# A change to a kernel

A Trainium2 kernel in raw Bass. Each change is traced through the code before it is run; then its result is given, and at the end why.

## The inputs

From the reference program:

~~~python
kernel_name = 'mk_prb_d2_jaxref_r8_4517a7'
~~~

The reference program's inputs, by name, type and shape:

~~~text
L0_attn_h: float32 [16, 256, 128]
L0_attn_Wqvk: float32 [128, 384]
L0_attn_Wo: float32 [128, 128]
L0_ffn_router_w: float32 [8, 128]
L0_ffn_router_b: float32 [8]
L0_ffn_W: float32 [8, 128, 256]
L0_ffn_V: float32 [8, 128, 256]
L0_ffn_W_out: float32 [8, 256, 128]
L1_attn_Wq: float32 [8, 16, 16]
L1_attn_Wk: float32 [8, 16, 16]
L1_attn_Wv: float32 [8, 16, 16]
L1_attn_W1: float32 [128, 128]
L1_attn_W2: float32 [128, 128]
L1_attn_gn_w: float32 [128]
L1_attn_gn_b: float32 [128]
L1_ffn_Wr: float32 [128, 8]
L1_ffn_br: float32 [8]
L1_ffn_W1: float32 [8, 128, 512]
L1_ffn_b1: float32 [8, 512]
L1_ffn_W2: float32 [8, 512, 128]
L1_ffn_b2: float32 [8, 128]
~~~

## The kernel

This version passes the check below. Parts that the changes do not touch are left out, as marked.

~~~python
from contextlib import ExitStack
import concourse.bass as bass
from concourse import mybir
F32 = mybir.dt.float32
F32R = mybir.dt.float32r
BF16 = mybir.dt.bfloat16
U32 = mybir.dt.uint32
ALU = mybir.AluOpType
ACT = mybir.ActivationFunctionType
AX = mybir.AxisListType
ds = bass.ds
P = 128
B, S, D = 16, 256, 128
N = B * S
NT = N // P
# ... lines 16 to 43 left out
def build(nc, a, out):
    ctx = ExitStack()
    with ctx:
# ... lines 47 to 65 left out
        before = sb("before", [P, P], BF16)
# ... lines 67 to 239 left out
        def num(g): return g[0] * RING + g[1]
# ... lines 241 to 243 left out
        def known(g): return isinstance(g[0], int)
# ... lines 245 to 259 left out
        def past(g, n):
            return not known(g) or num(g) >= n
        def due(g, after):
            if (g[1] - after) % 2 or not past(g, after) or known(g) and num(g) - after >= 2 * B:
                return None
            return div(plus(g, -after), 2)
        def within(g, total):
            return not known(g) or num(g) < total
# ... lines 268 to 270 left out
        def known_block(j): return j if isinstance(j, int) else None
# ... lines 272 to 286 left out
        def filled(b, v, each):
            return b // 4 * each if isinstance(b, int) else (b - v) * (each // 4)
        def more(b, k):
            return not isinstance(b, int) or b + k < B
# ... lines 291 to 299 left out
        EARLY, LATE = slice(0, NT * 3 // 4), slice(NT * 3 // 4, NT)
# ... lines 301 to 310 left out
        def ahead_of_all(g): return known(g) and num(g) == 1
# ... lines 312 to 317 left out
        def _(sp):
# ... lines 319 to 346 left out
            def keep0(b, v):
                if more(b, 3):
                    keep_xn(b + 3, (v + 3) % 4)
                if isinstance(b, int) and b - (B - 4) in (0, 1):
# ... lines 351 to 377 left out
            def bring_back(b, u):
                for place in range(2):
                    sp.wait_ge(o_moved[place], b * 16 + 16)
                if not isinstance(b, int) or b >= 2:
# ... lines 382 to 512 left out
        def _(pool):
# ... lines 514 to 580 left out
            for c, y in enumerate((xn, y_more)):
                nc.gpsimd.tensor_tensor(y[:, LATE, :], y[:, LATE, :], pick_p[:, c, LATE].unsqueeze(2).broadcast_to([P, NT // 4, D]), ALU.mult)\
                    .then_inc(mixed, 1)
            pool.wait_ge(mixed, 2)
            nc.gpsimd.tensor_tensor(xn[:, LATE, :], xn[:, LATE, :], y_more[:, LATE, :], ALU.add).then_inc(mixed, 1)
# ... lines 586 to 600 left out
            def step(b, u, e):
                if not isinstance(b, int) or b == 3:
                    pool.wait_ge(pv1_done, b * 2 + 2)
                    values(b + 2, u % 2)
                if more(b, -1) and (not isinstance(b, int) or b >= 1):
# ... lines 606 to 651 left out
        def _(act):
# ... lines 653 to 664 left out
            def parts0(b, v):
# ... lines 666 to 676 left out
                if not isinstance(b, int) or b >= 1:
                    middle_parts(b - 1, (v - 1) % 4)
            deviation(0, 0)
            deviation(1, 1)
            turn_x(0, 0)
            turn_x(1, 1)
            deviation(2, 2)
            run_sequences(act, parts0, peel=4)
            middle_parts(B - 1, 3)
            def negate_max(g):
                act.wait_ge(mtr_done, num(g) + 1)
                if past(g, 4):
                    act.wait_ge(mrow_in[at(g, 4)], div(g, 4) * 16)
                nc.scalar.activation(m_neg[:, at(g, 4), :], ps_m, ACT.Copy, scale=-1.0).then_inc(mneg_done, 1)
            def put_attention(b, u, src):
                act.wait_ge(wo_mm, b + 1)
                if not isinstance(b, int) or b >= 2:
                    act.wait_ge(x_attn, b - 1)
                nc.scalar.activation(at_ring[:, u, :, :].rearrange("p t c -> p (t c)"), src, ACT.Copy).then_inc(at_put, 1)
            def evacuate(g):
                act.wait_ge(pv_done, num(g) + 1)
                if past(g, 4):
                    act.wait_ge(o_moved[at(g, 4) // 2], div(g, 4) * 16)
                nc.scalar.activation(o_ring[:, at(g, 4), :], ps_o, ACT.Copy).then_inc(o_evac, 1)
            wait_kept(act, 1)
            act.wait_ge(qk_lo, B + CREDIT)
            for n in range(2):
                negate_max((0, n))
            def slot(g, late=False):
                if within(plus(g, 2), G0):
                    negate_max(plus(g, 2))
                act.wait_ge(st_done, num(g) + 1)
                if past(g, 2):
                    act.wait_ge(pv_done, num(g) - 1)
                nc.scalar.activation(probs[:, at(g, 2), :, :], ps[:, 3:6, :], ACT.Exp, scale=float(D) ** -0.5)\
                  .then_inc(exp_done, 1)
                if past(g, 1):
                    evacuate(plus(g, -1))
                if known(g) and num(g) == 1:
                    act.wait_ge(pick_d, 1)
                    nc.scalar.activation(r_s[:, 1, 0, :], r_s[:, 0, 0, :], ACT.Exp).then_inc(pick_e, 1)
                if g[1] % GPB0 == 2 and past(g, 14):
                    put_attention(div(plus(g, -14), GPB0), 1 - g[1] // GPB0 % 2, ps_at)
            def middle():
                for c in range(SLOTS // 512):
                    act.wait_ge(xgt_mm, c + 1)
                    nc.scalar.activation(xgT[:, c * 512:(c + 1) * 512], ps[:, c, :], ACT.Copy).then_inc(xgt_put, 1)
                for e in range(E):
                    act.wait_ge(up_mm, e + 1)
                    if e >= 1:
                        act.wait_ge(gate_s, e)
                    nc.scalar.activation(act_s[:, :, :].rearrange("p c t -> p (c t)"), ps[:, 2 + e % 2, :], ACT.Sigmoid)\
                      .then_inc(sig_done, 1)
                    if e >= 1:
                        put_down(e - 1)
                put_down(E - 1)
            def put_down(e):
                act.wait_ge(down_mm, e + 1)
                nc.scalar.activation(y_sb[:, 2 * e:2 * e + 2, :].rearrange("p c d -> p (c d)"), ps[:, 4 + e % 2, 0:2 * D], ACT.Copy)\
                  .then_inc(y_put, 1)
            run_slots(act, G0, slot, middle, peel=2)
            def deviation1(n, tiles):
                act.wait_ge(var_ready, B + n)
                nc.scalar.activation(std[:, tiles], var[:, tiles], ACT.Sqrt).then_inc(std_ready, 1)
            deviation1(1, EARLY)
            evacuate((0, G0 - 1))
            def middle_parts1(b, v):
                act.wait_ge(qk1_res, b + 1 + CREDIT)
                nc.scalar.activation(qk1_p[:, v, :, 1, :], qk1_rest[:, v % 2, :, :], ACT.Copy).then_inc(qk1_mid, 1)
            def normalise(b, u):
                if not isinstance(b, int) or b >= 7:
                    act.wait_ge(rstd_ready, B + 4)
                t = b * TB + 1
                nc.scalar.activation(xn1_ring[:, u, 1, :], x[:, ds(t, 1), :].rearrange("p o c -> p (o c)"), ACT.Identity,
                                     bias=shift[:, ds(t, 1)], scale=rstd[:, ds(t, 1)]).then_inc(xn_second, 1)
            def high_x(b, v):
                act.wait_ge(tr_done, B + b + 1)
                act.wait_ge(p1_mm, b + 1)
                act.wait_ge(kept[v], filled(b, v, 16) + 16 * B // 4)
                nc.scalar.activation(r32(xr[:, v, 0, :]), ps_t1(v % 2), ACT.Copy).then_inc(xh_put, 1)
            def parts(b, v):
# ... lines 758 to 763 stand in the diff
                if more(b, 2):
                    high_x(b + 2, (v + 2) % 4)
                if more(b, 3):
                    act.wait_ge(tr_done, B + b + 2)
                    normalise(b + 3, 1 - u)
                if not isinstance(b, int) or b >= 1:
                    middle_parts1(b - 1, (v - 1) % 4)
            act.wait_ge(rstd_ready, B + 2)
            act.wait_ge(pv_done, G0)
            normalise(0, 0)
            normalise(1, 1)
            high_x(0, 0)
            normalise(2, 0)
            high_x(1, 1)
# ... lines 778 to 784 stand in the diff
                    put_attention(LATE_OUT[b], LATE_OUT[b] % 2, ps_t1((b + 1) % 2))
            run_sequences(act, step1, peel=4)
            middle_parts1(B - 1, 3)
            def hidden_unit(j, m):
                n = j * UNITS + m
                act.wait_ge(h_mm, n + 1)
                if known_block(j) != 0 or m >= 4:
                    act.wait_ge(f_hi, n - 3)
                    act.wait_ge(f_lo[m % 2], j * (UNITS // 2) + m // 2 - 1)
                nc.scalar.activation(f[:, m % 4, :], ps[:, m % 4, :], ACT.Relu, bias=b1[:, m:m + 1]).then_inc(f_done, 1)
            def put_heads(g):
                heads = ps_r1.rearrange("p (t h r) -> p t h r", t=TB, h=GH)[:, :, :, 0:HD1]
                if known(g) and num(g) == 0:
                    for v in range(4):
                        act.wait_ge(qk1_stored[v], 16 * (B // 4 + 1))
                act.wait_ge(turned1, num(g) + 1)
                if past(g, 8):
                    act.wait_ge(z_a, div(g, 2) - 3)
                nc.scalar.activation(ret[:, g[1] // 2 % 4, :, g[1] % 2 * GH * HD1:(g[1] % 2 + 1) * GH * HD1]
                                     .rearrange("p t (h d) -> p t h d", h=GH),
                                     heads, ACT.Copy)
                u = g[1] // 2 % 2
                if past(g, 4):
                    act.wait_ge(ss_done, div(g, 2) - 1)
                nc.scalar.activation(sq[:, u, :, g[1] % 2 * GH * HD1:(g[1] % 2 + 1) * GH * HD1]
                                     .rearrange("p t (h d) -> p t h d", h=GH), heads, ACT.Square).then_inc(ret_put, 1)
            def evacuate1(g):
                act.wait_ge(pv1_done, num(g) + 1)
                if past(g, 2):
                    act.wait_ge(turned1, num(g) - 1)
                nc.scalar.activation(o1_ring[:, at(g, 2), :], ps_o1, ACT.Copy).then_inc(o1_evac, 1)
            act.wait_ge(lg1_put, B + CREDIT)
            def slot(g, late=False):
                u = at(g, 2)
                if known(g) and num(g) == 1:
                    for v in range(3):
                        act.wait_ge(kept[v], 2 * 16 * B // 4)
                    act.wait_ge(qk1_lo, B + CREDIT)
                b = due(g, 5)
                if b is not None:
                    act.wait_ge(ss_done, b + 1)
                    if past(g, 9):
                        act.wait_ge(rden_done, B + b - 1)
                    nc.scalar.activation(sd1[:, half_ring(g, 5), :, :], ss1[:, half_ring(g, 5), :, :], ACT.Sqrt,
                                         bias=eps[:, 0:1], scale=1.0 / HD1).then_inc(sd_done, 1)
                if within(g, G1):
                    act.wait_ge(s1_done, num(g) + 1)
                    if past(g, 2):
                        act.wait_ge(pv1_done, num(g) - 1)
                    nc.scalar.activation(sc[:, u, 2, :], ps_sc(u, 2), ACT.Copy).then_inc(copied, 1)
                if past(g, 1) and within(plus(g, -1), G1):
                    evacuate1(plus(g, -1))
                if known(g) and num(g) == 1:
                    act.wait_ge(pick_d, 2)
                    nc.scalar.activation(p1_x[:, 1, :, :], p1_x[:, 0, :, :], ACT.Exp).then_inc(pick_e, 1)
                b = due(g, 8)
                if b is not None:
                    act.wait_ge(wo_mm, B + b + 1)
                    if past(g, 12):
                        act.wait_ge(x_attn, B + b - 1)
                    nc.scalar.activation(at1_ring[:, half_ring(g, 8), :, :].rearrange("p t c -> p (t c)"), ps_at1, ACT.Copy).then_inc(at_put, 1)
                if known(g) and num(g) == GATES:
                    act.wait_ge(gt_mm, 1)
                    nc.scalar.activation(gT[:, :], ps_at1, ACT.Copy).then_inc(gt_put, 1)
                if past(g, 2) and within(plus(g, -2), G1):
                    put_heads(plus(g, -2))
                b = due(g, 7)
                if b is not None:
                    act.wait_ge(zt_mm, b + 1)
                    if past(g, 11):
                        act.wait_ge(wo_mm, B + b - 1)
                    nc.scalar.activation(zT[:, half_ring(g, 7), :], ps_zt, ACT.Copy).then_inc(zt_put, 1)
                if g[1] % 4 == 2 and within(g, G1):
                    e, v = div(g, 4), g[1] // 4 % 2
                    act.wait_ge(raw_in[v], div(g, RING) * 16 + 16)
                    nc.scalar.activation(r32(w1_h[:, ds(e, 1), :].rearrange("p o f -> p (o f)")), w_raw[:, v, :], ACT.Copy).then_inc(w1_hi, 1)
                if known(g) and 0 <= num(g) - G1 - 2 < AHEAD:
                    hidden_unit(0, num(g) - G1 - 2)
            run_slots(act, G1, slot, tail=TAIL1)
            def body(j):
# ... lines 865 to 868 left out
        def _(dve):
# ... lines 870 to 890 left out
            def parts0(b, v):
                if not isinstance(b, int) or b >= 1:
# ... lines 893 to 896 left out
                if isinstance(b, int) and b in (0, 3):
# ... lines 898 to 900 left out
                if more(b, 3):
# ... lines 902 to 904 left out
                    if not isinstance(b, int) or b >= 1:
# ... lines 906 to 910 left out
                if isinstance(b, int) and b == B - 4:
# ... lines 912 to 944 left out
                then(nc.vector.tensor_reduce(r_s[:, 4, 0, :], r_a[:, 1, :, :], AX.X, ALU.max))
                last = nc.vector.tensor_tensor(picked[:, c, :, :], r_a[:, 1, :, :], r_s[:, 4, 0, :].unsqueeze(2).broadcast_to(by_expert), ALU.is_equal)
                then(last)
                if c:
                    nc.vector.tensor_tensor(chosen[:, :, :], picked[:, 0, :, :], picked[:, 1, :, :], ALU.add).then_inc(counted, 1)
                    nc.vector.tensor_tensor(r_s[:, 0, 0, :], r_s[:, 3, 0, :], r_s[:, 2, 0, :], ALU.subtract).then_inc(pick_d, 1)
            ahead, totals, so_far = r_b[:, 0, :, :], r_a[:, 0, :, :], r_a[:, 1, :, :]
            def take_counts():
                dve.wait_ge(counted, 2)
                for n, dst in enumerate((ahead, totals)):
                    last = nc.vector.tensor_copy(dst, ps_count(n).rearrange("p (t e) -> p t e", e=E))
                last.then_inc(counted, 1)
            place, expert, full, row, keep = (r_s[:, k, :, :] for k in (3, 4, 5, 6, 7))
            def count_ahead():
                dve.wait_ge(counted, 3)
                for e in range(E):
                    scan = nc.vector.tensor_tensor_scan(so_far[:, :, e], ones_t[:, :], totals[:, :, e], 0.0, ALU.mult, ALU.add)
                then(scan)
                then(nc.vector.tensor_tensor(r_b[:, 1, :, :], so_far, totals, ALU.subtract))
                then(nc.vector.tensor_tensor(rank[:, :, :], ahead, r_b[:, 1, :, :], ALU.add))
            def pick_places():
                for c in range(2):
                    nc.vector.tensor_tensor(r_a[:, c, :, :], picked[:, c, :, :], rank[:, :, :], ALU.mult)
                    last = nc.vector.tensor_tensor(r_b[:, c, :, :], picked[:, c, :, :], rank_e[:, 0, :].unsqueeze(1).broadcast_to(by_expert), ALU.mult)
                then(last)
            def index_in():
                nc.vector.tensor_reduce(place, r_a[:, :, :, :], AX.X, ALU.add)
                then(nc.vector.tensor_reduce(expert, r_b[:, :, :, :], AX.X, ALU.add))
                nc.vector.scalar_tensor_tensor(out=row, in0=expert, scalar=float(CAP), in1=place, op0=ALU.mult, op1=ALU.add)
                then(nc.vector.tensor_scalar(full, place, CAP - 0.5, float(2 * SLOTS), ALU.is_gt, ALU.mult))
                nc.vector.tensor_tensor(slot_in[:, :, :], row, full, ALU.add).then_inc(indexed, 1)
            def index_out():
                dve.wait_ge(indexed, 1)
                nc.vector.tensor_scalar(keep, place, CAP - 0.5, None, ALU.is_lt)
                then(nc.vector.tensor_scalar(full, row, float(-SLOTS), None, ALU.add))
                then(nc.vector.tensor_tensor(row, full, keep, ALU.mult))
                nc.vector.tensor_scalar(slot_out[:, :, :], row, float(SLOTS), None, ALU.add).then_inc(indexed, 1)
            def weigh_experts():
                dve.wait_ge(pick_e, 1)
                then(nc.vector.tensor_scalar(r_s[:, 2, 0, :], r_s[:, 1, 0, :], 1.0, None, ALU.add))
                then(nc.vector.reciprocal(pick_p[:, 0, :], r_s[:, 2, 0, :]))
                then(nc.vector.tensor_tensor(pick_p[:, 1, :], r_s[:, 1, 0, :], pick_p[:, 0, :], ALU.mult))
            def centre_values():
                w_v = w1_raw[:, 2 * P:3 * P].rearrange("p (h d) -> p h d", h=H1)
                then(nc.vector.tensor_reduce(rb1_s[:, 0:H1], w_v, AX.X, ALU.add))
                then(nc.vector.scalar_tensor_tensor(out=w_v, in0=rb1_s[:, 0:H1].unsqueeze(2).broadcast_to([P, H1, HD1]), scalar=-1.0 / HD1,
                                                    in1=w_v, op0=ALU.mult, op1=ALU.add))
            def split_layer1(parts, src):
                hi, lo = parts
                then(nc.vector.tensor_copy(r32(hi[:, :]), src))
                nc.vector.tensor_tensor(r32(lo[:, :]), src, hi[:, :], ALU.subtract).then_inc(consts_ready, 1)
            def row_max(g):
                dve.wait_ge(s_done, num(g) + 1)
                if past(g, 2):
                    dve.wait_ge(mtr_done, num(g) - 1)
                first = 3 if ahead_of_all(g) else 0
                nc.vector.tensor_reduce(m8[:, at(g, 2), :, 0], ps[:, first, :].rearrange("p (h k) -> p h k", h=GH), AX.X, ALU.max)
                nc.vector.tensor_reduce(m8[:, at(g, 2), :, 1], ps[:, first + 1:first + 3, :].rearrange("p c (h k) -> p (c h) k", h=2),
                                        AX.X, ALU.max).then_inc(max_done, 1)
            mark_best(0)
            pick_first(0)
            row_max((0, 0))
            row_max((0, 1))
            row_max((0, 2))
            mark_best(1)
            def variance_of(tiles):
                dve.wait_ge(x1_done, tiles.stop // (NT // 8))
                for t in range(tiles.start, tiles.stop):
                    nc.vector.bn_aggr(moments[:, t, :], stats1[:, t, :]).then_inc(moments_done, 1)
                dve.wait_ge(moments_done, NT + tiles.stop)
                nc.vector.tensor_scalar(var[:, tiles], moments[:, tiles, 1], EPS, None, ALU.add).then_inc(var_ready, 1)
            def slot(g, late=False):
                if known(g) and num(g) == 1:
                    take_counts()
                if within(plus(g, 3), G0):
                    row_max(plus(g, 3))
                if known(g) and num(g) == 0:
                    pick_first(1)
                if known(g) and num(g) == 2:
                    count_ahead()
                    pick_places()
                if known(g) and num(g) == 3:
                    index_in()
                if known(g) and num(g) == 4:
                    index_out()
                if known(g) and num(g) == 5:
                    weigh_experts()
                if known(g) and num(g) == G0 - 1:
                    variance_of(EARLY)
                if g[1] % GPB0 == 3 and past(g, 11):
                    divide(div(plus(g, -11), GPB0), g[1] // GPB0 % 2)
                if g[1] % GPB0 == 3 and past(g, 15):
                    add_attention(div(plus(g, -15), GPB0), 1 - g[1] // GPB0 % 2)
                if g[1] % GPB0 == 3 and past(g, 7):
                    invert(div(plus(g, -7), GPB0))
                if late and g[1] % GPB0 < 2:
                    add_expert(div(plus(g, -(MIDDLE + 1) * RING), GPB0), g[1] // GPB0 % 2, g[1] % GPB0)
                if late and g[1] % GPB0 == 2:
                    stats_of(div(plus(g, -(MIDDLE + 1) * RING), GPB0))
            def invert(b):
                dve.wait_ge(den_in, b * 16 + 16)
                if not isinstance(b, int) or b >= 1:
                    dve.wait_ge(rden_out, b * 16)
                nc.vector.reciprocal(rden[:, :], den[:, :]).then_inc(rden_done, 1)
            def divide(b, u):
                dve.wait_ge(wv_in[u], (b - u) * 16 + 32)
                if not isinstance(b, int) or b >= 2:
                    dve.wait_ge(wo_mm, b - 1)
                nc.vector.tensor_tensor(wvn[:, u, :], wv_ring[:, u, :], rden_ring[:, u, :], ALU.mult).then_inc(wvn_done, 1)
            def add_attention(b, u):
                dve.wait_ge(at_put, b + 1)
                tiles = x[:, ds(b * TB, TB), :]
                nc.vector.tensor_tensor(tiles, tiles, at_ring[:, u, :, :], ALU.add).then_inc(x_attn, 1)
            def add_expert(k, u, c):
                if c == 0:
                    dve.wait_ge(x_attn, k * 2 + 2)
                    dve.wait_ge(gathered[u], (k - u) * 64 + 128)
                for v in range(NT // 8):
                    tile = ds(k * (NT // 8) + v, 1)
                    row = x[:, tile, :].rearrange("p o c -> p (o c)")
                    nc.vector.scalar_tensor_tensor(out=row, in0=(xn, y_more)[c][:, tile, :].rearrange("p o c -> p (o c)"),
                                                   scalar=pick_p[:, c, tile], in1=row, op0=ALU.mult, op1=ALU.add).then_inc(x1_half, 1)
                dve.wait_ge(x1_half, k * (NT // 4) + (c + 1) * (NT // 8))
            def add_mixed(k):
                dve.wait_ge(mixed, 3)
                dve.wait_ge(x_attn, k * 2 + 2)
                tiles = slice(k * NT // 8, (k + 1) * NT // 8)
                nc.vector.tensor_tensor(x[:, tiles, :], x[:, tiles, :], xn[:, tiles, :], ALU.add).then_inc(x1_half, 1)
                dve.wait_ge(x1_half, LATE.start * 2 + k - 5)
            def stats_of(k):
                for v in range(NT // 8):
                    tile = ds(k * (NT // 8) + v, 1)
                    last = nc.vector.bn_stats(stats1[:, tile, :].rearrange("p o c -> p (o c)"), x[:, tile, :].rearrange("p o c -> p (o c)"))
                last.then_inc(x1_done, 1)
            def middle():
                for e in range(E):
                    dve.wait_ge(sig_done, e + 1)
                    if e >= 1:
                        dve.wait_ge(gated, e)
                    nc.vector.tensor_tensor(act_t[:, :, :].rearrange("p c t -> p (c t)"), ps[:, 2 + e % 2, :],
                                            act_s[:, :, :].rearrange("p c t -> p (c t)"), ALU.mult).then_inc(gate_s, 1)
                    dve.wait_ge(gate_s, e + 1)
                    if e >= 2:
                        dve.wait_ge(down_mm, e - 1)
                    nc.vector.tensor_tensor(act_g[:, e % 2, :, :].rearrange("p c t -> p (c t)"), ps[:, e % 2, :],
                                            act_t[:, :, :].rearrange("p c t -> p (c t)"), ALU.mult).then_inc(gated, 1)
                    if e == 2:
                        centre_values()
                    if e == 3:
                        split_layer1(w1_qk, w1_raw[:, 0:2 * P])
                    if e == 4:
                        split_layer1(w1_p, w1_raw[:, 2 * P:])
            run_slots(dve, G0, slot, middle, peel=2)
            def shift_of(n, tiles):
                dve.wait_ge(std_ready, B + n)
                nc.vector.reciprocal(rstd[:, tiles], std[:, tiles]).then_inc(rstd_ready, 1)
                dve.wait_ge(rstd_ready, B + 2 * n - 1)
                nc.vector.scalar_tensor_tensor(out=shift[:, tiles], in0=moments[:, tiles, 0], scalar=-1.0, in1=rstd[:, tiles],
                                               op0=ALU.mult, op1=ALU.mult).then_inc(rstd_ready, 1)
            shift_of(1, EARLY)
            def normalise(b, u):
                t = b * TB
                nc.vector.tensor_scalar(xn1_ring[:, u, 0, :], x[:, ds(t, 1), :].rearrange("p o c -> p (o c)"),
                                        moments[:, ds(t, 1), 0], rstd[:, ds(t, 1)], ALU.subtract, ALU.mult).then_inc(xn_ready, 1)
            def low_x(b, v):
                dve.wait_ge(xh_put, b + 1)
                nc.vector.tensor_tensor(r32(xr[:, v, 1, :]), ps_t1(v % 2), xr[:, v, 0, :], ALU.subtract).then_inc(xl_put, 1)
            dve.wait_ge(pv_done, G0)
            normalise(0, 0)
            normalise(1, 1)
            dve.wait_ge(tr_done, B + 1)
            normalise(2, 0)
            low_x(0, 0)
            low_x(1, 1)
            dve.wait_ge(late_in, 12 * 16)
            invert(B - 1)
            def rest1(b, v):
                dve.wait_ge(qk1_hi, b + 1)
                dve.wait_ge(qk1_lo, b + 1)
                nc.vector.tensor_tensor(qk1_rest[:, v % 2, :, :], qk1_s[:, v % 2, :, :], qk1_p[:, v, :, 0, :], ALU.subtract).then_inc(qk1_res, 1)
            def parts(b, v):
                u = v % 2
                dve.wait_ge(qk1_mm, b + 1)
                dve.wait_ge(qk1_res, b + 1)
                nc.vector.tensor_tensor(qk1_s[:, u, :, :], ps_qk1(u).rearrange("p (c t) -> p c t", c=2), gam[:, :, :], ALU.mult).then_inc(qk1_scaled, 1)
                if not isinstance(b, int) or b >= 1:
                    rest1(b - 1, (v - 1) % 4)
                dve.wait_ge(sg_put, b + 1)
                nc.vector.tensor_copy(v1[:, ds(b * TB, TB), :, :].rearrange("p t h d -> p t (h d)"), p1_both(u)[:, :, 0:D])
                nc.vector.tensor_tensor(logits1[:, ds(b * TB, TB), :], p1_both(u)[:, :, 2 * D:PROJ1],
                                        rb1[:, :].unsqueeze(1).broadcast_to([P, TB, E]), ALU.add).then_inc(lg1_put, 1)
                if more(b, 3):
                    dve.wait_ge(tr_done, B + b + 2)
                    normalise(b + 3, 1 - u)
                if more(b, 2):
                    low_x(b + 2, (v + 2) % 4)
            def step1(b, v):
                parts(b, v)
                if isinstance(b, int) and b == 0:
                    divide(B - 2, 0)
                if isinstance(b, int) and b == 1:
                    divide(B - 1, 1)
                    add_attention(B - 3, 1)
                    add_mixed(6)
# ... lines 1149 to 1156 stand in the diff
                    shift_of(2, LATE)
            run_sequences(dve, step1, peel=4)
            rest1(B - 1, 3)
            dve.wait_ge(qk1_res, B + CREDIT)
            def slot(g, late=False):
                u = at(g, 2)
                if known(g) and num(g) == 1:
                    for v in range(2):
                        dve.wait_ge(kept[v], 2 * 16 * B // 4)
                if within(g, G1):
                    dve.wait_ge(s1_done, num(g) + 1)
                    if past(g, 2):
                        dve.wait_ge(pv1_done, num(g) - 1)
                    nc.vector.tensor_tensor(sc[:, u, 0:2, :].rearrange("p c (h t) -> p (c h) t", h=GH),
                                            ps[:, 3 * u:3 * u + 2, :].rearrange("p c (h t) -> p (c h) t", h=GH),
                                            upto[:, :].unsqueeze(1).broadcast_to([P, 2 * GH, P]), ALU.mult).then_inc(masked, 1)
                b, v = due(g, 4), half_ring(g, 4)
                if b is not None:
                    dve.wait_ge(ret_put, b * 2 + 2)
                    if past(g, 8):
                        dve.wait_ge(sd_done, b - 1)
                    nc.vector.tensor_reduce(ss1[:, v, :, :], sq[:, v, :, :].rearrange("p t (h d) -> p t h d", h=H1), AX.X, ALU.add)\
                        .then_inc(ss_done, 1)
                b, v = due(g, 5), half_ring(g, 5)
                if b is not None:
                    dve.wait_ge(sd_done, b + 1)
                    if past(g, 9):
                        dve.wait_ge(z_a, b - 1)
                        dve.wait_ge(zt_mm, b - 1)
                    nc.vector.reciprocal(rs1[:, v, :, :], sd1[:, v, :, :]).then_inc(rden_done, 1)
                    dve.wait_ge(rden_done, B + b + 1)
                    nc.vector.tensor_tensor(z[:, v, :, :].rearrange("p t (h d) -> p t h d", h=H1),
                                            ret[:, (g[1] - 5) // 2 % 4, :, :].rearrange("p t (h d) -> p t h d", h=H1),
                                            rs1[:, v, :, :].unsqueeze(3).broadcast_to([P, TB, H1, HD1]), ALU.mult).then_inc(z_a, 1)
                b, v = due(g, 8), half_ring(g, 8)
                if b is not None:
                    dve.wait_ge(at_put, B + b + 1)
                    tiles = x[:, ds(b * TB, TB), :]
                    nc.vector.tensor_tensor(tiles, tiles, at1_ring[:, v, :, :], ALU.add).then_inc(x_attn, 1)
                if known(g) and num(g) == 0:
                    less_max()
                if known(g) and num(g) == 2:
                    normalise_probs()
                if known(g) and 3 <= num(g) < RING:
                    for j in ((0, 1), (2, 3), (4, 5), (6,), (7,))[num(g) - 3]:
                        compare(j)
                if known(g) and 0 <= num(g) - (G1 - RING) < SUMS:
                    sum_before(num(g) - (G1 - RING))
                if known(g) and num(g) == GATES - 2:
                    keep_experts()
                if known(g) and num(g) == G1 + 1:
                    dve.wait_ge(pv1_done, G1)
                    split_weights(0)
                if known(g) and num(g) == G1 + 4:
                    split_unit(0, 0)
                if known(g) and num(g) == G1 + 5:
                    split_unit(0, 1)
                    split_weights(1)
            def less_max():
                dve.wait_ge(lg1_put, B + CREDIT)
                then(nc.vector.tensor_reduce(p1_s[:, 0, :], logits1[:, :, :], AX.X, ALU.max))
                nc.vector.tensor_tensor(p1_x[:, 0, :, :], logits1[:, :, :], p1_s[:, 0, :].unsqueeze(2).broadcast_to(by_expert), ALU.subtract)\
                    .then_inc(pick_d, 1)
            def normalise_probs():
                dve.wait_ge(pick_e, 2)
                then(nc.vector.tensor_reduce(p1_s[:, 1, :], p1_x[:, 1, :, :], AX.X, ALU.add))
                then(nc.vector.reciprocal(p1_s[:, 2, :], p1_s[:, 1, :]))
                then(nc.vector.tensor_tensor(p1[:, :, :], p1_x[:, 1, :, :], p1_s[:, 2, :].unsqueeze(2).broadcast_to(by_expert), ALU.mult))
            def split_weights(e):
                dve.wait_ge(raw_in[e % 2], E // 2 * 16 + e // 2 * 16 + 16)
                nc.vector.tensor_copy(r32(w2_h[:, e, :]), w_raw[:, e % 2, :]).then_inc(w2_hi, 1)
                if e >= 2:
                    dve.wait_ge(w2_hi, e + 1)
                    dve.wait_ge(w2_lo, 2)
                    nc.vector.tensor_tensor(r32(w2_l[:, e, :]), w_raw[:, e % 2, :], w2_h[:, e, :], ALU.subtract).then_inc(w2_lo, 1)
            def split_unit(j, m):
                n = j * UNITS + m
                dve.wait_ge(f_done, n + 1)
                if known_block(j) != 0 or m >= 4:
                    dve.wait_ge(y_mm, n - 3)
                nc.vector.tensor_copy(r32(f_h[:, m % 4, :]), f[:, m % 4, :]).then_inc(f_hi, 1)
                final = known_block(j) == NB - 1 and m == UNITS - 1
                if m % 2 == 0 or final:
# ... lines 1240 to 1297 left out
        def _(pe):
# ... lines 1299 to 1323 left out
            def scores(g):
# ... lines 1325 to 1329 left out
                if past(g, 2):
                    pe.wait_ge(max_done, 1 if known(g) and num(g) == 2 else num(g))
# ... lines 1332 to 1396 left out
            def slot(g, late=False):
                if known(g) and num(g) == 1:
# ... lines 1399 to 1401 left out
                if known(g) and num(g) == 1:
# ... lines 1403 to 1479 left out
            def step(b, v):
                products(b, v)
                if isinstance(b, int) and b - 1 in LATE_OUT:
# ... lines 1483 to 1485 left out
                if isinstance(b, int) and b in LATE_OUT:
# ... lines 1487 to 1502 left out
            def weigh1(g, projected=None):
# ... lines 1504 to 1506 left out
                if known(g) and num(g) == 0:
                    pe.wait_ge(lg1_put, B + CREDIT)
                if not known(g):
                    pe.wait_ge(v1_here, div(g, 2) - 2)
                def value(t, h):
                    return v1[:, num(g) // 2 * TB + t, h, :] if known(g) else v1_ring[:, u, t, h, :]
# ... lines 1513 to 1541 left out
            def slot(g, late=False):
                if within(g, G1):
                    scores1(g)
                if known(g) and num(g) == G1 + 1:
                    pe.wait_ge(masked, G1)
                    pe.wait_ge(copied, G1)
                if known(g) and 0 <= num(g) - G1 - 1 <= AHEAD:
                    hidden(0, num(g) - G1 - 1)
                b = due(g, 8)
                if b is not None:
                    pe.wait_ge(o1_evac, G1 if not within(plus(g, -2), G1) else num(g) - 1)
                    pe.wait_ge(zt_put, b + 1)
                    if known(g) and num(g) == GATES + 1:
# ... lines 1555 to 1563 left out
                if known(g) and num(g) == GATES:
# ... lines 1565 to 1674 left out
~~~

## The check

Each version is built for the chip and then run in the instruction-level simulator with its race detector on. The run must end, and the outputs must be finite and agree with the reference within bounds. A version can fail by a data race, a semaphore race, a deadlock, NaN or inf, wrong values, a read of memory that it has not written, or a refusal by the build. The simulator fills memory that was never written with NaN and refuses most reads of bytes that still belong to an earlier tile.

## Change 1, to the kernel above

~~~diff
--- before.py
+++ after.py
@@ -758,6 +758,8 @@
                 u = v % 2
                 act.wait_ge(p1_mm, b + 1 + CREDIT)
                 nc.scalar.activation(sg[:, ds(b * TB, TB), :], p1_both(u)[:, :, D:2 * D], ACT.Silu).then_inc(sg_put, 1)
+                if isinstance(b, int) and b == 3:
+                    deviation1(2, LATE)
                 act.wait_ge(qk1_scaled, b + 1 + CREDIT)
                 act.wait_ge(qk1_stored[v], filled(b, v, 16) + 16)
                 nc.scalar.activation(qk1_p[:, v, :, 0, :], qk1_s[:, u, :, :], ACT.Copy).then_inc(qk1_hi, 1)
@@ -778,7 +780,6 @@
             def step1(b, v):
                 parts(b, v)
                 if isinstance(b, int) and b == 3:
-                    deviation1(2, LATE)
                     act.wait_ge(std_ready, B + 2)
                     nc.scalar.activation(warm[:, :], std[:, 0:1], ACT.Silu)
                 if isinstance(b, int) and b in LATE_OUT:
@@ -1149,8 +1150,8 @@
                 if isinstance(b, int) and b == 2:
                     add_attention(B - 2, 0)
                     stats_of(6)
+                if isinstance(b, int) and b == 3:
                     add_attention(B - 1, 1)
-                if isinstance(b, int) and b == 3:
                     add_mixed(7)
                     stats_of(7)
                     variance_of(LATE)
~~~

### Trace

1. The hunks in order.
 - Hunk 1 (ACT `parts`): `deviation1(2, LATE)` now sits inside block 3, after the Silu that raises `sg_put` and before the `qk1_scaled` wait. It waits on `var_ready`, reads `var`, writes `std` and raises `std_ready`.
 - Hunk 2 (ACT `step1`): the same call leaves its old place after `parts(3, 3)`. The `std_ready` wait and the `warm` Silu stay.
 - Hunk 3 (DVE `step1`): `add_attention(B - 1, 1)` moves from b = 2 to b = 3, ahead of `add_mixed(7)`. It touches x tiles 30 and 31, `at_ring[:, 1]`, `at_put` and `x_attn`.

2. Sizes: N = 4096, NT = 32, so EARLY is tiles 0..23 and LATE is 24..31. `run_sequences(act, step1, peel=4)` and its DVE twin guard work with `isinstance(b, int)`, and the passing code relies on b == 3 being an integer block.

3. Which increment can satisfy the moved call? It starts with `act.wait_ge(var_ready, B + n)`, which is 18 for n = 2. `variance_of` raises `var_ready` once per call. EARLY runs in the last layer-0 slot and meets `deviation1(1, EARLY)`, which waits for 17. The increment to 18 comes from `variance_of(LATE)`, which the printed diff places in DVE `step1` under b == 3.

4. Where does that stand on DVE? `step1(b, v)` opens with `parts(b, v)`, so all of `parts(3, 3)` comes first on the queue. Its waits, taken in order, need an ACT producer ahead of the moved call.
 - `qk1_mm` ≥ 4 comes from the projection side, and the ACT change leaves it alone.
 - `qk1_res` ≥ 4 concerns older blocks. DVE's rest1(0) and rest1(1) have been issued, and CREDIT covers the remainder as it did before.
 - `rest1(2, 2)` needs `qk1_hi` ≥ 3, raised by ACT block 2, which is already past.
 - `sg_put` ≥ 4 is raised by the Silu directly above the inserted call, so that one closes.
 - `tr_done` ≥ B + 5 stands before `normalise(6, 0)`. Its producer is in left-out lines.
 - `if more(b, 2): low_x(b + 2, (v + 2) % 4)` gives `low_x(5, 1)`, which begins with `dve.wait_ge(xh_put, b + 1)`, so `xh_put` ≥ 6.

5. Who raises `xh_put` to 6? `high_x` ends with `.then_inc(xh_put, 1)`. ACT issues `high_x(0, 0)` and `high_x(1, 1)` before the loop, then `high_x(b + 2, ...)` inside `parts`: block 0 gives number 2, block 1 gives 3, block 2 gives 4. That is five increments by the end of block 2. The sixth is `high_x(5, 1)` in ACT's `parts(3, 3)`, printed below the lines where the moved call now sits.

6. Could a spare count in `xh_put` release DVE? The waits are `b + 1` with no CREDIT term, and `low_x(0, 0)` asks for 1 straight after `high_x(0, 0)`. Each `low_x` reads the `xr[:, v, 0, :]` just written by its partner, so a surplus would leave that read unguarded. The counts fit a semaphore starting at zero here.

7. The two queues together. ACT stops in block 3 at `var_ready` ≥ 18, with `high_x(5, 1)` behind it. DVE stops in block 3 at `xh_put` ≥ 6, with `variance_of(LATE)` behind it. The Trainium skill states that ScalarE and VectorE queues are strict FIFO, so neither later instruction can overtake its wait. The cycle closes on every schedule. Previously the ACT call followed the whole of `parts(3, 3)`, so `high_x(5, 1)` was already issued.

8. Does the moved `add_attention(15, 1)` make a second fault? `stats_of(6)` reads tiles 24..27, which are blocks 12 and 13, so it does not need block 15. `add_mixed(7)` waits for `x_attn` ≥ 16, and the sixteenth increment is still directly above it in DVE order. LATE_OUT's values are in left-out lines, so the ACT and PE timing of block 15's attention stays unsettled. DVE does not reach this place anyway.

9. Does the operand side change anything? The Sqrt still reads `var[:, 24:32]` and writes `std[:, 24:32]`, with the same shapes and memory. Only its order relative to `high_x(5, 1)` matters.

10. Weighing: no earlier race or bad value appears in the printed lines, and the ACT/DVE cycle at block 3 of the second layer is certain. The forecast is a hang with ACT waiting on `var_ready` and DVE waiting on `xh_put`.

Verdict before the run: it deadlocks (chance of passing: 3 in 100).

### Result

The version deadlocked.

~~~text
DeadlockException: Deadlock detected!
simulate(): machine quiescent with 9 timeline(s) still parked — deadlock:
  Core 0: ACT waits for DVE, DVE waits for ACT.
  The program has branches, so an instruction said to be still to come may never run.
  Core 0: ACT is stuck at I-3389 (Activation, kernel.py:740): var_ready (Sem111) is 17 and must be >= 18. DVE I-5926 (TensorScalarPtr, kernel.py:1016) would add 1, but comes 16 instructions after I-5905, where DVE is stuck.
  Core 0: DVE is stuck at I-5905 (TensorTensor, kernel.py:1112): xh_put (Sem183) is 5 and must be >= 6. ACT I-3396 (Activation, kernel.py:756) would add 1, but comes 4 instructions after I-3389, where ACT is stuck; 6 more instructions would add to it.
  Core 0: PL is stuck at I-1919 (TensorTensor, kernel.py:589): qk1_mid (Sem190) is 2 and must be >= 3. ACT I-3400 (Activation, kernel.py:745) would add 1, but comes 6 instructions after I-3389, where ACT is stuck; 9 more instructions would add to it.
  Core 0: PE is stuck at I-9542 (EventSemaphore, just before kernel.py:1460): xn_second (Sem115) is 6 and must be >= 7. ACT I-3398 (Activation, kernel.py:750) would add 1, but comes 5 instructions after I-3389, where ACT is stuck; 5 more instructions would add to it.
  Core 0: SP is stuck at I-944 (DMACopy, kernel.py:420): qk1_lo (Sem191) is 4 and must be >= 5. P
~~~

## Trying a fix

Steps 5 and 7 found this: ACT I-3389 waits for var_ready 18, and DVE I-5905 for xh_put 6. The sixth increment, ACT I-3396, is high_x(5, 1), four instructions behind the moved deviation1(2, LATE). That call must follow high_x(5, 1).

~~~diff
--- before.py
+++ after.py
@@ -759,6 +759,4 @@
                 act.wait_ge(p1_mm, b + 1 + CREDIT)
                 nc.scalar.activation(sg[:, ds(b * TB, TB), :], p1_both(u)[:, :, D:2 * D], ACT.Silu).then_inc(sg_put, 1)
-                if isinstance(b, int) and b == 3:
-                    deviation1(2, LATE)
                 act.wait_ge(qk1_scaled, b + 1 + CREDIT)
                 act.wait_ge(qk1_stored[v], filled(b, v, 16) + 16)
@@ -766,4 +764,6 @@
                 if more(b, 2):
                     high_x(b + 2, (v + 2) % 4)
+                if isinstance(b, int) and b == 3:
+                    deviation1(2, LATE)
                 if more(b, 3):
                     act.wait_ge(tr_done, B + b + 2)
~~~

ACT now raises xh_put to 6 before it waits for var_ready 18. DVE then needs at_put 16, mixed 3 and its own counts, none raised by normalise(6, 0) or middle_parts1(2, 2), which stay behind the call. The old b == 2 wait implies that at_put 16 precedes ACT block 3. Left-out PE lines that relied on the old place of add_attention(15, 1) are the remaining risk, and a small one. Chance of passing: 88 in 100.

The patched version passed the check.

The pass confirms that the cycle is gone and that block 15's attention may be added at `b == 3`; the patched version was not run on a chip. The patch cures the fault, giving up the Sqrt's place ahead of the block-3 `qk1_p` copy and `high_x(5, 1)`. "That call must follow high_x(5, 1)" holds only while `variance_of(LATE)` stays behind DVE's `parts(3, 3)`. The forecast's `at_put` inference rests on the version before the change having passed with DVE's `at_put` wait at `b == 2`; the values of `LATE_OUT` and `CREDIT` are in left-out lines.

## Why change 1 failed

The rule is that a wait must not stand ahead, on its own in-order queue, of an instruction that its producer needs first. The order comes from the code; strict FIFO on ScalarE and VectorE comes from the Trainium skill. Before the change, the call followed the whole of ACT's `parts(3, 3)`, which kept the pair apart.

A chip would hang too, since the waits can never be met; this was not run there.

The trace in hindsight. The forecast was right. Steps 3 to 5 decided it, and step 7 joined the two queues; their counts agree with the message.

Step 4 rested on unprinted lines for CREDIT and for the producers of `qk1_mm` and `tr_done`; it also passed over the `qk1_lo` wait in `rest1(2, 2)`. DVE's stop at the `low_x` instruction settles that it got through all of these.

Step 6's doubt about spare counts is settled by the printed value of `xh_put`. Step 8 left the timing of block 15's attention open. The patched version keeps that call at `b == 3` and passes, so the later place makes no second fault that the check finds.

To carry over. When a wait is moved earlier on one engine's in-order queue, list the increments it now stands ahead of, and check whether the engine that must satisfy it waits for one of them, directly or through another engine, before its own increment.
